# A change to a kernel

A Trainium2 kernel in Tile for eight cores. Each change is traced through the code before it is run; then its result is given, and at the end why.

## The inputs

From the reference program:

~~~python
kernel_name = 'mk_recurrent_d1_jaxref_r4_c70a21'
~~~

The reference program's inputs, by name, type and shape, before any split over the cores:

~~~text
L0_attn_x: bfloat16 [4, 1024, 256]
L0_attn_W_q: bfloat16 [256, 256]
L0_attn_W_k: bfloat16 [256, 256]
L0_attn_W_v: bfloat16 [256, 256]
L0_attn_W_o: bfloat16 [256, 256]
L0_ffn_wqkv: bfloat16 [2, 256, 1536]
L0_ffn_q_scale: bfloat16 [2, 64]
L0_ffn_k_scale: bfloat16 [2, 64]
L0_ffn_wo: bfloat16 [2, 512, 256]
L0_ffn_ln_g: bfloat16 [2, 256]
L0_ffn_ln_b: bfloat16 [2, 256]
L0_ffn_w1: bfloat16 [2, 256, 1364]
L0_ffn_b1: bfloat16 [2, 1364]
L0_ffn_w2: bfloat16 [2, 682, 256]
L0_ffn_b2: bfloat16 [2, 256]
~~~

## The kernel

This version passes the check below.

~~~python
import contextlib
import itertools
import ml_dtypes
import numpy as np
from concourse import bass, mybir
from concourse.kernels.custom_comms.operand import DstId, remote_transfer
from concourse.kernels.custom_comms.subchip_allgather import plan
from concourse.libnrt import TRN2_NUM_CORES_PER_NODE, PhysicalAddress, get_dma_mask_from_physical, logical_to_physical_core_id
BF = mybir.dt.bfloat16
F32 = mybir.dt.float32
AF = mybir.ActivationFunctionType
ALU = mybir.AluOpType
ENG = mybir.EngineType
GROUPS = [list(range(8))]
HID = 682
LN_EPS = 1e-5
DH = 64
FILLS = [[0, 2, 2, 1, 1, 1, 3, 4, 4, 2, 2, 3], [1, 2, 1, 1, 1, 1, 2, 2, 2, 1, 1, 1]]
T = [slice(256, 512), slice(0, 256)]
ORDER = (2, 3, 0, 1)
SEGS = [[(1, 0, 2, 0), (3, 2, 2, 256)], [(0, 0, 1, 0), (2, 1, 2, 128), (4, 3, 1, 384)]]
def input_shard_spec():
    return {
        "L0_attn_x": (("core_a", "core_b"), None, None),
        "L0_attn_W_q": ("hbm", None),
        "L0_attn_W_k": ("hbm", None),
        "L0_attn_W_v": ("hbm", None),
    }
def _tables():
    half = np.arange(0, DH, 2, dtype=np.float64)
    inv = 1.0 / 10000.0 ** (half / DH)
    t = np.arange(-128, 512, dtype=np.float64)
    fr = t[:, None] * inv[None, :]
    base = (half + 0.4 * DH) / (1.4 * DH)
    sc = base[None, :] ** ((t[:, None] - 192.0) / 64.0)
    cos, sin = np.cos(fr), np.sin(fr)
    cols = [(cos * sc).T[:, 128:], (sin * sc).T[:, 128:], (cos / sc).T, (sin / sc).T]
    return np.concatenate(cols, 1).astype(ml_dtypes.bfloat16)
def _consts():
    out = np.zeros((128, 512), np.float32)
    p = np.arange(128)
    out[:, 0:128] = np.eye(128)
    out[:, 128:256] = np.eye(128) - 1.0 / 256.0
    out[:, 256:384] = np.where(p[None, :] > p[:, None], -1e30, 0.0)
    out[:, 384:512] = p[:, None] // 32 == p[None, :] // 32
    return out.astype(ml_dtypes.bfloat16)
PIECES = [(0, slice(0, 512)), (1, slice(0, 256)), (1, slice(256, 512))]
def gather(tc, every, fin, halves):
    NODE = TRN2_NUM_CORES_PER_NODE
    same = plan(2, 0) == plan(2, 1)
    with tc.collective(replica_groups=GROUPS, shared_outs=[every[:]], sems=3, alternate_barrier_sems=True) as cc:
        for i in halves:
            for arm in tc.SwitchCoreId([ENG.Pool], n=NODE if same else 4 * NODE):
                node = arm.node_id_4 & 1
                first = arm.logical % NODE // 8 * 8
                cores = [logical_to_physical_core_id(first + r, node, trn_type="TRN2") for r in range(8)]
                me = arm.logical % 8
                pa = PhysicalAddress.from_phys(cores[0])
                masks = [get_dma_mask_from_physical(c, cores[0]) for c in cores]
                for n, (half, cols) in enumerate(PIECES):
                    if half == i:
                        cc.remote_dma_fused([remote_transfer(dst_ids=[DstId(rid=pa.rid, pnc=pa.pnc)], dma_engine_mask=masks[me], remote_sem=cc.sems[n].sem, src=fin[:, i, cols], dst=every[:, i, me, cols])])
                for n, (half, cols) in enumerate(PIECES):
                    if half == i and me == 0:
                        cc.wait_inc(cc.sems[n], sum(m.bit_count() for m in masks), acquire=[every[:, half, :, cols]])
def chunk(c):
    return (c * 128, 128 if c < 5 else 42)
def kernel(tc, ins, outs):
    nc = tc.nc
    sel_np = np.zeros((8, 128, 2), np.float32)
    sel_np[1::2, :, 0] = 1.0
    consts = (nc.inline_tensor(sel_np.reshape(8 * 128, 2), name="sel_tab"), nc.inline_tensor(_tables(), name="rot_tab"), nc.inline_tensor(_consts(), name="cst_tab"))
    pids = (nc.vector.partition_id(), nc.sync.partition_id())
    with tc.tile_pool(name="chk", bufs=1) as chk:
        unsafe = program(tc, ins, outs, consts, pids, chk)
        with tc.If(unsafe != 0):
            program(tc, ins, outs, consts, pids, None)
def program(tc, ins, outs, consts, pids, chk):
    nc = tc.nc
    out = outs[0]
    x = ins["L0_attn_x"]
    mmul = nc.tensor.matmul
    sel_d, tab_d, cst_d = consts
    pid_v, pid_s = pids
    exact = chk is None
    if not exact:
        rcs = chk.tile([128, 128], F32, name="rcs")
        rok = chk.tile([128, 128], F32, name="rok")
        cnt = chk.tile([128, 1], F32, name="cnt")
        cntb = chk.tile([128, 1], BF, name="cntb")
        cnts = chk.tile([128, 8, 1], BF, name="cnts")
        bad = chk.tile([1, 8], F32, name="bad")
        badi = chk.tile([1, 1], mybir.dt.int32, name="badi")
    with contextlib.ExitStack() as ctx:
        E = ctx.enter_context
        cst = E(tc.tile_pool(name="cst", bufs=1))
        wk = E(tc.tile_pool(name="wk", bufs=2))
        psS = E(tc.psum_pool(name="psS", bufs=3))
        psA = E(tc.psum_pool(name="psA", bufs=1))
        psM = E(tc.psum_pool(name="psM", bufs=1))
        E(tc.manual_schedule(engines={ENG.Activation, ENG.DVE, ENG.PE, ENG.Pool}))
        def mm():
            return psM.tile([128, 512], F32, name="mm", tag="mm")
        def mmb():
            return psM.tile([128, 1024], BF, name="mmb", tag="mm")
        def S2():
            return psS.tile([128, 2, 512], F32, name="S2", tag="S2")
        def S2b():
            return psS.tile([128, 2, 1024], BF, name="S2b", tag="S2")
        def rsqrt(dst, src, bias):
            nc.scalar.activation(dst, src, AF.Ln, bias=bias)
            nc.scalar.activation(dst, dst, AF.Exp, scale=-0.5)
        nc.scalar.preload_act_table_set("natural_log_exp_and_others")
        wsrc = cst.tile([128, 512], BF, name="wsrc")
        nc.gpsimd.memset(wsrc[:], 0.5)
        def pre(p, n):
            for _ in range(n):
                mmul(p, wsrc[:, 0:128], wsrc[:], start=True, stop=True)
        hv = pid_v % 2
        half = cst.tile([128, 1], BF, name="half")
        nc.vector.tensor_copy(half[:], wsrc[:, bass.ds(hv * 256, 1)])
        epsc = cst.tile([128, 1], F32, name="epsc")
        nc.gpsimd.memset(epsc[:], LN_EPS)
        tiny = cst.tile([128, 1], F32, name="tiny")
        nc.gpsimd.memset(tiny[:], 1e-30)
        xs = cst.tile([128, 8, 256], BF, name="xs")
        xv = x.rearrange("b (n p) d -> p (b n) d", p=128)
        for i in range(4):
            (nc.sync if i % 2 == 0 else nc.scalar).dma_start(out=xs[:, 2 * i : 2 * i + 2, :], in_=xv[:, 2 * i : 2 * i + 2, :])
        cons = cst.tile([128, 512], BF, name="cons")
        nc.sync.dma_start(out=cons[:], in_=cst_d[:, :])
        ident, cen, negM, heads = cons[:, 0:128], cons[:, 128:256], cons[:, 256:384], cons[:, 384:512]
        wA = {}
        for n in ("q", "k", "v"):
            wA[n] = cst.tile([128, 256], BF, name="wA" + n)
            nc.scalar.dma_start(out=wA[n][:], in_=ins["L0_attn_W_" + n][:, :])
        wrot = [cst.tile([128, 2, 2, 2, 8, 32], BF, name=f"wrot{l}", tag="wrot") for l in range(2)]
        wqkv = [cst.tile([128, 2, 1536], BF, name=f"wqkv{l}", tag="wqkv") for l in range(2)]
        wo = [cst.tile([128, 4, 256], BF, name=f"wo{l}") for l in range(2)]
        w1 = [cst.tile([128, 2, 2 * HID], BF, name=f"w1{l}") for l in range(2)]
        w2 = [cst.tile([128, 6, 256], BF, name=f"w2{l}") for l in range(2)]
        rowt = cst.tile([33, 4 * 256 + 2 * HID], BF, name="rowt")
        rows = [rowt[0:1, :], rowt[32:33, :]]
        qks = [cst.tile([128, 128], BF, name=f"qks{l}") for l in range(2)]
        tab = cst.tile([128, 2304], BF, name="tab")
        tabq = [cst.tile([128, 2, 2, 512], BF, name=f"tabq{l}", tag="tabq") for l in range(2)]
        tabk = [cst.tile([128, 2, 2, 640], BF, name=f"tabk{l}", tag="tabk") for l in range(2)]
        woA = cst.tile([128, 2, 256], BF, name="woA")
        sel = cst.tile([128, 2], F32, name="sel")
        def load_qkv(l, eng):
            eng.dma_start(out=qks[l][:, 0:64], in_=ins["L0_ffn_q_scale"][l : l + 1, :].to_broadcast([128, 64]))
            eng.dma_start(out=qks[l][:, 64:128], in_=ins["L0_ffn_k_scale"][l : l + 1, :].to_broadcast([128, 64]))
            eng.dma_start(out=wqkv[l][:], in_=ins["L0_ffn_wqkv"][l].rearrange("(k p) n -> p k n", p=128))
            for i in range(4) if l == 0 else ():
                eng.dma_start(out=tab[32 * i : 32 * i + 32, :], in_=tab_d[:, :])
        def load_rest(l, eng):
            eng.dma_start(out=wo[l][:], in_=ins["L0_ffn_wo"][l].rearrange("(k p) n -> p k n", p=128))
            eng.dma_start(out=rows[l][:, 0:256], in_=ins["L0_ffn_ln_g"][l : l + 1, :])
            eng.dma_start(out=rows[l][:, 256:512], in_=ins["L0_ffn_ln_b"][l : l + 1, :])
            eng.dma_start(out=rows[l][:, 512:768], in_=ins["L0_ffn_b2"][l : l + 1, :])
            eng.dma_start(out=rows[l][:, 1024 : 1024 + 2 * HID], in_=ins["L0_ffn_b1"][l : l + 1, :])
            eng.dma_start(out=w1[l][:], in_=ins["L0_ffn_w1"][l].rearrange("(k p) n -> p k n", p=128))
            eng.dma_start(out=w2[l][:, 0:5, :], in_=ins["L0_ffn_w2"][l, 0:640].rearrange("(k p) n -> p k n", p=128))
            eng.dma_start(out=w2[l][0:42, 5, :], in_=ins["L0_ffn_w2"][l, 640:682])
        load_qkv(0, nc.sync)
        nc.sync.dma_start(out=sel[:], in_=sel_d[bass.ds(pid_s * 128, 128), :])
        load_rest(0, nc.sync)
        nc.sync.dma_start(out=woA[:], in_=ins["L0_attn_W_o"].rearrange("(k p) n -> p k n", p=128))
        load_rest(1, nc.sync)
        load_qkv(1, nc.sync)
        WT = {n: cst.tile([128, 2, 2, 4, 32], BF, name="WT" + n) for n in ("q", "k")}
        for n in ("q", "k"):
            nc.gpsimd.memset(WT[n][:], 0.0)
        xnT = cst.tile([128, 2, 129 + 1024], BF, name="xnT")
        nc.gpsimd.memset(xnT[:, :, 0:129], 0.0)
        VA = cst.tile([128, 8, 8, 17], BF, name="VA")
        nc.gpsimd.memset(VA[:, :, :, 16:17], 1.0)
        ones = cst.tile([128, 64], BF, name="ones")
        nc.gpsimd.memset(ones[:], 1.0)
        zrow = cst.tile([33, 128], BF, name="zrow")
        nc.gpsimd.memset(zrow[:], 0.0)
        inv256 = cst.tile([128, 128], BF, name="inv256")
        nc.gpsimd.memset(inv256[:], 1.0 / 256.0)
        ncen = cst.tile([128, 128], BF, name="ncen")
        nc.gpsimd.memset(ncen[:], -1.0 / 256.0)
        WTv = cst.tile([128, 2, 128], BF, name="WTv")
        QT = cst.tile([128, 2, 1024], BF, name="QT")
        KT = cst.tile([128, 2, 1024], BF, name="KT")
        KM = cst.tile([128, 4, 2, 1024], BF, name="KM", tag="KM")
        for i in range(2):
            nc.gpsimd.memset(KM[:].bitcast(F32)[:, :, :, 256 * i : 256 * i + 256], 0.0)
        woT = cst.tile([128, 3, 256], BF, name="woT")
        oA = cst.tile([128, 8, 2, 4, 16], BF, name="oA")
        oP = cst.tile([128, 512], BF, name="oP")
        def k_apart(half):
            for j in range(4):
                r, t = slice(32 * j, 32 * j + 32), slice(512 * half, 512 * half + 512)
                nc.gpsimd.tensor_copy(KM[r, j, :, t], KT[r, :, t])
        def a_prep():
            pt = S2b()
            for i, n in enumerate(("k", "q", "v")):
                for k in range(2):
                    nc.tensor.transpose(pt[:, 0, 256 * i + 128 * k : 256 * i + 128 * k + 128], wA[n][:, 128 * k : 128 * k + 128], ident)
            for i, n in enumerate(("k", "q", "v")):
                for k in range(2):
                    v = pt[:, 0, 256 * i + 128 * k : 256 * i + 128 * k + 128]
                    if n == "v":
                        nc.scalar.copy(out=WTv[:, k, :], in_=v)
                    else:
                        nc.scalar.copy(out=WT[n][:, k, :, :, 0:16], in_=v.rearrange("p (g h d) -> p g h d", g=2, h=4))
        def a_qkv():
            for n, dst in (("k", KT), ("q", QT)):
                S = S2()
                for g in range(2):
                    for k in range(2):
                        mmul(S[:, g, :], WT[n][:, k, g].rearrange("p a b -> p (a b)"), xnT[:, k, 129:641], start=(k == 0), stop=(k == 1))
                nc.scalar.copy(out=dst[:, :, 0:512], in_=S[:])
                if n == "k":
                    k_apart(0)
                yield
            p = mm()
            for b in range(4):
                for k in range(2):
                    mmul(p[:, 128 * b : 128 * b + 128], xnT[:, k, 129 + 128 * b : 257 + 128 * b], WTv[:, k, :], start=(k == 0), stop=(k == 1))
            nc.scalar.copy(out=VA[:, 0:4, :, 0:16], in_=p[:].rearrange("p (n h d) -> p n h d", n=4, h=8))
            yield
        def a_qkv1():
            tok = slice(641, 1153)
            for n, dst in (("k", KT), ("q", QT)):
                S = S2()
                for g in range(2):
                    for k in range(2):
                        mmul(S[:, g, :], WT[n][:, k, g].rearrange("p a b -> p (a b)"), xnT[:, k, tok], start=(k == 0), stop=(k == 1))
                nc.scalar.copy(out=dst[:, :, 512:1024], in_=S[:])
                if n == "k":
                    k_apart(1)
                yield
            p = S2()[:, 0, :]
            for b in range(4):
                for k in range(2):
                    mmul(p[:, 128 * b : 128 * b + 128], xnT[:, k, 641 + 128 * b : 769 + 128 * b], WTv[:, k, :], start=(k == 0), stop=(k == 1))
            nc.scalar.copy(out=VA[:, 4:8, :, 0:16], in_=p.rearrange("p (n h d) -> p n h d", n=4, h=8))
        def a_units(depth):
            pend = []
            def group(qh, g):
                acc, nk = [], 4 * qh + 4
                def pv(kb, hp, P):
                    if not acc:
                        acc.append(psA.tile([128, 4, 4, 17], F32, name="acc", tag="acc"))
                    for j in range(2):
                        jj = 2 * hp + j
                        for q in range(max(0, kb - 4 * qh), 4):
                            mmul(acc[0][:, q, jj, :], P[:, j, 128 * q : 128 * q + 128], VA[:, kb, 4 * g + jj, :], start=(kb == 0 and jj == 0 and q == 0), stop=(kb == nk - 1 and jj == 3 and q == 3))
                    if (kb, hp) == (nk - 1, 1):
                        u0 = 64 + 32 * qh + 16 * g
                        rc = wk.tile([128, 16], F32, name="rcA") if exact else rcs[:, u0 : u0 + 16]
                        rc = rc[:, 0:16].rearrange("p (a b) -> p a b", a=4)
                        nc.vector.reciprocal(rc.unsqueeze(3), acc[0][:, :, :, 16:17])
                        nc.vector.tensor_tensor(oA[:, 4 * qh : 4 * qh + 4, g], acc[0][:, :, :, 0:16], rc.unsqueeze(3).to_broadcast([128, 4, 4, 16]), op=ALU.mult)
                return pv
            for qh in range(2):
                for g in range(2):
                    nk = 4 * qh + 4
                    pv = group(qh, g)
                    if exact:
                        nmA = wk.tile([128, 4, 4], BF, name="nmA")
                        for q in range(4):
                            n = 128 * (4 * qh + q + 1)
                            for jj in range(4):
                                r = slice(32 * jj, 32 * jj + 32)
                                S = S2()
                                lhs = QT[r, g, 512 * qh + 128 * q : 512 * qh + 128 * q + 128]
                                for b in range((n + 511) // 512):
                                    w = min(512, n - 512 * b)
                                    last = n <= 512 * b + 512
                                    mmul(S[:, b, 0:w], lhs, KT[r, g, 512 * b : 512 * b + w], start=True, stop=not last)
                                    if last:
                                        mmul(S[:, b, w - 128 : w], ident, negM, start=False, stop=True)
                                mx = wk.tile([128, 1], F32, name="mx")
                                nc.vector.tensor_reduce(mx[:], S[:].rearrange("p a b -> p (a b)")[:, 0:n], axis=mybir.AxisListType.X, op=ALU.max)
                                nc.vector.tensor_scalar(nmA[:, q, jj : jj + 1], mx[:], -1.0, None, op0=ALU.mult)
                    for kb in range(nk):
                        q0 = max(0, (kb - 4 * qh) * 128)
                        for hp in range(2):
                            S = S2()
                            for j in range(2):
                                jj = 2 * hp + j
                                mmul(S[:, j, q0:512], KM[:, jj, g, 128 * kb : 128 * kb + 128], QT[:, g, 512 * qh + q0 : 512 * qh + 512], start=True, stop=not exact)
                                for q in range(q0 // 128, 4) if exact else ():
                                    mmul(S[:, j, 128 * q : 128 * q + 128], nmA[:, q, jj : jj + 1].to_broadcast([128, 128]), ident, start=False, stop=(q == 3))
                            P = wk.tile([128, 2, 512], BF, name="PA", bufs=depth + 2)
                            nc.scalar.activation(P[:, :, q0:512], S[:, :, q0:512], AF.Exp, scale=0.25)
                            if kb >= 4 * qh:
                                v = P[:, :, q0 : q0 + 128]
                                nc.gpsimd.affine_select(v, v, pattern=[[0, 2], [1, 128]], base=0, channel_multiplier=-1, compare_op=ALU.is_ge, fill=0.0)
                            pend.append((pv, kb, hp, P))
                            if len(pend) > depth:
                                f, *a = pend.pop(0)
                                f(*a)
                            yield
            for f, *a in pend:
                f(*a)
        mv8 = cst.tile([128, 8, 2], F32, name="mv8")
        nm8 = cst.tile([128, 8], F32, name="nm8")
        rs8 = cst.tile([128, 8], F32, name="rs8")
        xn8 = cst.tile([128, 8, 256], BF, name="xn8", tag="h")
        def ln_stats(i):
            st = wk.tile([128, 6], F32, name="st")
            nc.vector.bn_stats(st[:], xs[:, i, :])
            nc.vector.bn_aggr(mv8[:, i, :], st[:])
        def ln_rs(g):
            rs = rs8[:, 4 * g : 4 * g + 4]
            rsqrt(rs, mv8[:, 4 * g : 4 * g + 4, 1], epsc[:])
            nc.vector.scalar_tensor_tensor(nm8[:, 4 * g : 4 * g + 4], mv8[:, 4 * g : 4 * g + 4, 0], -1.0, rs, op0=ALU.mult, op1=ALU.mult)
        def ln_xn(i, act):
            if act:
                nc.scalar.activation(xn8[:, i, :], xs[:, i, :], AF.Identity, scale=rs8[:, i : i + 1], bias=nm8[:, i : i + 1])
            else:
                nc.vector.tensor_scalar(xn8[:, i, :], xs[:, i, :], mv8[:, i, 0:1], rs8[:, i : i + 1], op0=ALU.subtract, op1=ALU.mult)
        def ln_tr(g, act, n):
            pt = S2b()
            for i in range(4 * g, 4 * g + 4):
                for k in range(2):
                    c = 512 * k + 128 * (i - 4 * g)
                    nc.tensor.transpose(pt[:, 0, c : c + 128], xn8[:, i, k * 128 : k * 128 + 128], ident)
            o, v = xnT[:, :, 129 + g * 512 : 641 + g * 512], pt[:, 0, :].rearrange("p (k t) -> p k t", k=2)
            if act:
                nc.scalar.copy(out=o, in_=v)
            else:
                nc.vector.tensor_copy(o, v)
            pre(S2()[:, 0, :], n)
        qc = [cst.tile([128, 4], F32, name=f"qc{l}") for l in range(2)]
        gb = [cst.tile([128, 6], F32, name=f"gb{l}") for l in range(2)]
        b1c = [cst.tile([128, 12], F32, name=f"b1c{l}") for l in range(2)]
        def prep_rot(l):
            wv = wqkv[l][:, :, 0:1024].rearrange("p k (i h s d) -> p k i h s d", i=2, h=8, s=2)
            for r in range(2):
                for k in range(2):
                    nc.gpsimd.tensor_copy(wrot[l][:, k, :, r], wv[:, k, :, :, r])
        def prep_scales(l):
            pc = mm()
            for i in range(4):
                for j in range(4):
                    mmul(pc[32 * j : 32 * j + 32, i : i + 1], qks[l][0:1, 32 * i : 32 * i + 32], ones[0:1, 0:1], start=True, stop=True, tile_position=(0, 32 * j))
            nc.vector.tensor_copy(qc[l][:], pc[:, 0:4])
        def prep_tab(l):
            for i, t in enumerate((tabq[l], tabk[l])):
                n = 512 + 128 * i
                for cs in range(2):
                    for r in range(2):
                        nc.vector.tensor_scalar(t[:, cs, r, :], tab[:, 1024 * i + n * cs : 1024 * i + n * cs + n], qc[l][:, 2 * i + r : 2 * i + r + 1], None, op0=ALU.mult)
                    yield
        def prep_ffn(l):
            o1 = ones[32 * l : 32 * l + 1, 0:1]
            S = mm()
            pc, pb = S[:, 0:6], S[:, 16:28]
            for j in range(3):
                for k in range(2):
                    mmul(pc[:, 2 * j + k : 2 * j + k + 1], rows[l][:, 256 * j + 128 * k : 256 * j + 128 * k + 128], o1, start=True, stop=True)
            nc.vector.tensor_copy(gb[l][:], pc[:, 0:6])
            lnb = wk.tile([128, 2], BF, name="lnb")
            nc.vector.tensor_copy(lnb[:], pc[:, 2:4])
            yield
            mmul(pb[:, 0:12], zrow[32 * l : 32 * l + 1, :], zrow[32 * l : 32 * l + 1, 0:12], start=True, stop=False)
            cols = [(part, c, *chunk(c)) for part in range(2) for c in range(6)]
            for part, c, s, w in cols:
                mmul(pb[0:w, 6 * part + c : 6 * part + c + 1], rows[l][:, 1024 + part * HID + s : 1024 + part * HID + s + w], o1, start=False, stop=False)
            for part, c, s, w in sorted(cols, key=lambda a: a[3]):
                for k in range(2):
                    mmul(pb[0:w, 6 * part + c : 6 * part + c + 1], w1[l][:, k, part * HID + s : part * HID + s + w], lnb[:, k : k + 1], start=False, stop=(part == 1 and c == 4 and k == 1))
            nc.vector.tensor_copy(b1c[l][:], pb[:, 0:12])
        def pair_exchange(recv, send):
            NODE = TRN2_NUM_CORES_PER_NODE
            same = plan(2, 0) == plan(2, 1)
            with tc.collective(replica_groups=GROUPS, shared_outs=[recv], sems=1, alternate_barrier_sems=True) as cc:
                for arm in tc.SwitchCoreId([ENG.Pool], n=NODE if same else 4 * NODE):
                    me = arm.logical % NODE
                    peer = logical_to_physical_core_id(me ^ 1, arm.node_id_4 & 1, trn_type="TRN2")
                    mask = get_dma_mask_from_physical(arm.pa.phys, peer)
                    pa = PhysicalAddress.from_phys(peer)
                    cc.remote_dma_fused([remote_transfer(dst_ids=[DstId(rid=pa.rid, pnc=pa.pnc)], dma_engine_mask=mask, remote_sem=cc.sems[0].sem, src=send(me % 2), dst=recv)])
                cc.wait_inc(cc.sems[0], 16, acquire=[recv])
        class Unit:
            def __init__(self, l, xin, qkT, i, G, n_pre=0):
                self.l, self.i = l, i
                self.own = own = G < 2
                self.n = n = 512 if own else 256
                self.q = qkT[:, i, G, :, 128:640] if own else qkT[:, 1, :, :, 0:128]
                self.tt = wk.tile([128, 2, 2, 512], BF, name="tt", bufs=2)
                self.sq = wk.tile([128, 2, 512], BF, name="sq", bufs=2)
                self.sb = wk.tile([128, 2, 512], BF, name="sb", bufs=3)
                self.S = S2()
                pre(self.S[:, 0, :], n_pre)
                for g, k in ((G, 0), (G, 1)) if own else ((0, 0), (0, 1), (1, 0), (1, 1)):
                    for r in range(2):
                        o = self.S[:, r, :] if own else self.S[:, r, 128 * g : 128 * g + 128]
                        w = wrot[l][:, k, i, r, 4 * g : 4 * g + 4].rearrange("p h d -> p (h d)")
                        mmul(o, w, xin[:, k, 129 - k : 641 - k] if own else xin[:, k, 1 - k : 129 - k], start=(k == 0), stop=(k == 1))
            def copy(self):
                nc.scalar.copy(out=self.sb[:, :, 0 : self.n], in_=self.S[:, :, 0 : self.n])
            def squares(self):
                b = self.sb[:, :, 0 : self.n]
                nc.vector.tensor_tensor(self.sq[:, :, 0 : self.n], b, b, op=ALU.mult)
            def products(self):
                if self.own:
                    t = tabk[self.l][:, :, :, 128:640] if self.i else tabq[self.l][:]
                    nc.vector.tensor_tensor(self.tt[:], self.sb[:].unsqueeze(1).to_broadcast([128, 2, 2, 512]), t, op=ALU.mult)
                    return
                b = self.sb[:, :, 0:256].rearrange("p r (c t) -> p r c t", c=2)
                for cs in range(2):
                    o = self.tt[:, cs, :, 0:256].rearrange("p r (c t) -> p r c t", c=2)
                    nc.vector.tensor_tensor(o, b, tabk[self.l][:, cs, :, 0:128].unsqueeze(2).to_broadcast([128, 2, 2, 128]), op=ALU.mult)
            def adds(self, eng):
                v = lambda cs, r: self.tt[:, cs, r, 0 : self.n] if self.own else self.tt[:, cs, r, 0 : self.n].rearrange("p (c t) -> p c t", c=2)
                o = lambda r: self.q[:, r] if self.own else self.q[:, :, r]
                eng.tensor_tensor(o(0), v(0, 0), v(1, 1), op=ALU.subtract)
                eng.tensor_tensor(o(1), v(0, 1), v(1, 0), op=ALU.add)
            def sums(self):
                self.ps = mm()
                for r in range(2):
                    mmul(self.ps[:, 0 : self.n], heads, self.sq[:, r, 0 : self.n], start=(r == 0), stop=(r == 1))
            def inv(self):
                self.ri = wk.tile([128, 512], F32, name="ri", bufs=3)
                ln = wk.tile([128, 512], F32, name="lnr", bufs=1)
                nc.scalar.activation(ln[:, 0 : self.n], self.ps[:, 0 : self.n], AF.Ln, bias=tiny[:])
                nc.scalar.activation(self.ri[:, 0 : self.n], ln[:, 0 : self.n], AF.Exp, scale=-0.5)
            def scale(self):
                w = self.n if self.own else 128
                for g in range(self.n // w):
                    q = self.q if self.own else self.q[:, g]
                    ri = self.ri[:, w * g : w * g + w].unsqueeze(1).to_broadcast([128, 2, w])
                    nc.vector.scalar_tensor_tensor(q, ri, 1e12, q, op0=ALU.min, op1=ALU.mult)
        def b_v(l, xin, vt, b, n, copy, n_pre=0):
            S = S2()
            pre(S[:, 0, :], n_pre)
            for i in range(n):
                c0 = (b + i) * 128 + 1
                for k in range(2):
                    mmul(S[:, i, :], xin[:, k, c0 - k : c0 - k + 128], wqkv[l][:, k, 1024:1536], start=(k == 0), stop=(k == 1))
            copy(vt[:, b : b + n, :, 0:64], S[:, 0:n].rearrange("p n (a b) -> p n a b", a=8))
        if exact:
            nmB = cst.tile([128, 8, 5, 1], BF, name="nmB")
            hal = cst.tile([128, 1], BF, name="hal")
            nc.vector.tensor_scalar(hal[:], sel[:, 0:1], 1.0, 1e30, op0=ALU.subtract, op1=ALU.mult)
        def b_max(qkT, G):
            for j in range(4):
                p = slice(32 * j, 32 * j + 32)
                S = S2()
                for w in range(4):
                    o = S[:, w // 2, 256 * (w % 2) : 256 * (w % 2) + 256]
                    for r in range(2):
                        mmul(o, qkT[p, 0, G, r, 128 + 128 * w : 256 + 128 * w], qkT[p, 1, G, r, 128 * w : 128 * w + 256], start=(r == 0 and w % 2 == 0), stop=False, tile_position=(32 * j, 0))
                    if w == 0:
                        mmul(o[:, 0:128], ident, hal[:].to_broadcast([128, 128]), start=False, stop=False)
                    mmul(o[:, 0:128], negM, ident, start=False, stop=False)
                    mmul(o[:, 128:256], ident, negM, start=False, stop=(w % 2 == 1))
                mx = wk.tile([128, 4], F32, name="mxB")
                nc.vector.tensor_reduce(mx[:].rearrange("p (a b) -> p a b", a=2), S[:].rearrange("p a (b c) -> p a b c", b=2), axis=mybir.AxisListType.X, op=ALU.max)
                nc.vector.tensor_scalar(nmB[:, 4 * G + j, 0:4, 0], mx[:], -1.0, None, op0=ALU.mult)
                nc.vector.tensor_tensor(nmB[:, 4 * G + j, 4], nmB[:, 4 * G + j, 0], hal[:], op=ALU.add)
        def b_score(qkT, G, t, n):
            if exact and t == 0:
                b_max(qkT, G)
            S = [S2(), S2()]
            pre(S[0][:, 0, :], n)
            for kb, w, n, c in SEGS[t]:
                for r in range(2):
                    for j in range(4):
                        p = slice(32 * j, 32 * j + 32)
                        mmul(S[j // 2][:, j % 2, c : c + 128 * n], qkT[p, 1, G, r, kb * 128 : kb * 128 + 128], qkT[p, 0, G, r, 128 + w * 128 : 128 + (w + n) * 128], start=(c == 0 and r == 0), stop=False, tile_position=(32 * j, 0))
            Ps = []
            for a in range(2):
                for j in range(2):
                    for i in range(4) if exact else ():
                        m = nmB[:, 4 * G + 2 * a + j, 4 if t == 1 and i == 0 else i]
                        mmul(S[a][:, j, 128 * i : 128 * i + 128], m.to_broadcast([128, 128]), ident, start=False, stop=False)
                    mmul(S[a][:, j, :].rearrange("p (a b) -> p a b", a=4)[:, t::2, :], negM, ident.unsqueeze(1).to_broadcast([128, 2, 128]), start=False, stop=True)
                P = wk.tile([128, 2, 4, 128], BF, name="P", bufs=6)
                nc.scalar.activation(P[:].rearrange("p a b c -> p a (b c)"), S[a][:], AF.Exp, scale=8.0)
                v = P[:, :, 1 - t :: 2, :]
                nc.gpsimd.affine_select(v, v, pattern=[[0, 2], [0, 2], [-1, 128]], base=0, channel_multiplier=1, compare_op=ALU.is_ge, fill=0.0)
                Ps.append(P)
            return Ps
        def b_pv(l, vt, hp, Ps):
            oN = wk.tile([128, 4, 2, 64], BF, name="oN", bufs=3)
            num = S2()
            for j in range(2):
                nv = num[:, j, 0:260].rearrange("p (w d) -> p w d", w=4)
                for t in range(2):
                    for kb, w, n, c in SEGS[t]:
                        for i in range(n):
                            mmul(nv[:, w + i, :], Ps[t][:, j, c // 128 + i, :], vt[:, kb, 2 * hp + j, :], start=(t == 0 and c + i == 0), stop=(t == 1 and c + 128 * i == 384))
            nv = num[:, :, 0:260].rearrange("p j (w d) -> p j w d", w=4)
            u0 = 32 * l + 8 * hp
            rc = wk.tile([128, 8], F32, name="rc") if exact else rcs[:, u0 : u0 + 8]
            rc = rc[:, 0:8].rearrange("p (a b) -> p a b", a=2)
            nc.vector.reciprocal(rc.unsqueeze(3), nv[:, :, :, 64:65])
            nc.vector.tensor_tensor(oN[:].rearrange("p w j d -> p j w d"), nv[:, :, :, 0:64], rc.unsqueeze(3).to_broadcast([128, 2, 4, 64]), op=ALU.mult)
            return oN
        def b_tr(oT, hp, oN):
            pt = mmb()
            for w in range(4):
                nc.tensor.transpose(pt[:, 128 * w : 128 * w + 128], oN[:, w].rearrange("p a b -> p (a b)"), ident)
            nc.vector.tensor_copy(oT[:, hp, :], pt[:, 0:512])
        def b_layer(l, xin, x1, qkT, vt, oT, fills, side):
            nc.gpsimd.tensor_copy(vt[:, 1:5, :, 64:65], ones[:, 0:32].rearrange("p (a b c) -> p a b c", a=4, b=8))
            nc.gpsimd.tensor_copy(vt[:, 0, :, 64:65], sel[:, 0:1].unsqueeze(1).to_broadcast([128, 8, 1]))
            U = lambda i, G, n=0: Unit(l, xin, qkT, i, G, n)
            Ps, oN = {}, {}
            def score(G, t, k):
                for a, P in enumerate(b_score(qkT, G, t, k)):
                    Ps.setdefault(2 * G + a, []).append(P)
            def work(u, eng=None):
                u.products()
                u.adds(eng or nc.vector)
            def step():
                fill(next(fills))
            q0 = U(0, 0)
            q0.copy()
            q0.squares()
            step()
            k0 = U(1, 0)
            k0.copy()
            next(side, None)
            q0.sums()
            work(q0)
            q0.inv()
            k0.squares()
            h = U(1, 2)
            next(side, None)
            k0.sums()
            work(k0)
            h.copy()
            k0.inv()
            q0.scale()
            h.squares()
            step()
            q1 = U(0, 1)
            next(side, None)
            h.sums()
            work(h)
            q1.copy()
            h.inv()
            k0.scale()
            q1.squares()
            step()
            next(side, None)
            k1 = U(1, 1)
            q1.sums()
            work(q1)
            h.scale()
            k1.copy()
            q1.inv()
            k1.squares()
            score(0, 0, 0)
            b_v(l, xin, vt, 1, 2, nc.scalar.copy)
            next(side, None)
            k1.sums()
            work(k1)
            q1.scale()
            k1.inv()
            step()
            k1.scale()
            next(side, None)
            step()
            b_v(l, xin, vt, 3, 2, nc.vector.tensor_copy)
            score(0, 1, 0)
            step()
            b_v(l, xin, vt, 0, 1, nc.scalar.copy)
            step()
            score(1, 0, 0)
            fill(1)
            oN[0] = b_pv(l, vt, 0, Ps[0])
            step()
            score(1, 1, 0)
            fill(1)
            oN[1] = b_pv(l, vt, 1, Ps[1])
            b_tr(oT, 0, oN[0])
            step()
            if l == 0:
                prep_scales(1)
                for _ in prep_tab(1):
                    pass
            b_tr(oT, 1, oN[1])
            step()
            oN[2] = b_pv(l, vt, 2, Ps[2])
            step()
            oN[3] = b_pv(l, vt, 3, Ps[3])
            b_tr(oT, 2, oN[2])
            step()
            S = S2()
            for hp in range(4):
                if hp == 2:
                    b_tr(oT, 3, oN[3])
                for dc in (1, 0):
                    mmul(S[:, dc, :], wo[l][:, hp, dc * 128 : dc * 128 + 128], oT[:, hp, :], start=(hp == 0), stop=(hp == 3))
            for a, n in ((255, 257), (0, 255)):
                for dc in (1, 0):
                    nc.vector.tensor_tensor(x1[:, dc, 1 + a : 1 + a + n], S[:, dc, a : a + n], xin[:, dc, 129 + a : 129 + a + n], op=ALU.add)
        def edge(x1, ev):
            pair_exchange(ev[:], lambda h: x1[:, 1, 511:513])
            nc.vector.tensor_scalar(x1[:, 1, 0:1], ev[:, 1:2], sel[:, 0:1], None, op0=ALU.mult)
        def b_ln(l, x1, side):
            prep = prep_ffn(l)
            h = cst.tile([128, 2, 512], BF, name="h", tag="h")
            X = [S2(), S2()]
            sq = wk.tile([128, 2, 512], BF, name="lsq", tag="sq", bufs=2)
            rstd = wk.tile([128, 512], F32, name="rstd", tag="lnr", bufs=1)
            for i, t in enumerate(T):
                for c in range(2):
                    for k in range(2):
                        mmul(X[i][:, 0, 256 * c : 256 * c + 256], cen if k == c else ncen[:], x1[:, k, 1 - k + t.start : 1 - k + t.stop], start=(k == 0), stop=(k == 1))
            for i in range(2):
                nc.scalar.activation(sq[:, i], X[i][:, 0, :], AF.Square)
            next(side, None)
            next(prep)
            for i in range(2):
                for c in range(2):
                    mmul(X[i][:, 1, 0:256], inv256[:], sq[:, i, 256 * c : 256 * c + 256], start=(c == 0), stop=(c == 1))
            for i, t in enumerate(T):
                rsqrt(rstd[:, t], X[i][:, 1, 0:256], epsc[:])
            nc.scalar.preload_act_table_set("gelu_and_others")
            next(side, None)
            for i, t in enumerate(T):
                for c in range(2):
                    nc.vector.scalar_tensor_tensor(h[:, c, t], X[i][:, 0, 256 * c : 256 * c + 256], gb[l][:, c : c + 1], rstd[:, t], op0=ALU.mult, op1=ALU.mult)
            next(prep, None)
            next(side, None)
            return h
        def b_ffn(l, h, down, between):
            hid = cst.tile([128, 6, 512], BF, name="hid", tag="hid")
            placed = []
            for n in range(6):
                i, c0 = n // 3, 2 * (n % 3)
                S = S2()
                for j in range(2):
                    s, w = chunk(c0 + j)
                    for part in (1, 0):
                        for k in range(2):
                            mmul(S[0:w, j, 256 * part : 256 * part + 256], w1[l][:, k, part * HID + s : part * HID + s + w], h[:, k, T[i]], start=(k == 0), stop=(k == 1))
                g = wk.tile([128, 2, 256], BF, name="g", bufs=2)
                for j in range(2):
                    w = chunk(c0 + j)[1]
                    nc.scalar.activation(g[0:w, j], S[0:w, j, 256:512], AF.Gelu, bias=b1c[l][0:w, 6 + c0 + j : 7 + c0 + j])
                for j in range(2):
                    c = c0 + j
                    w = chunk(c)[1]
                    nc.vector.scalar_tensor_tensor(hid[0:w, c, T[i]], S[0:w, j, 0:256], b1c[l][0:w, c : c + 1], g[0:w, j], op0=ALU.add, op1=ALU.mult)
                between(n)
                placed.append((i, c0))
                while len(placed) > (2 if n in (1, 2, 4) else 1):
                    half, c = placed.pop(0)
                    down(hid, half, c)
                    down(hid, half, c + 1)
                    if c == 4:
                        yield half
            down(hid, 1, 4)
            down(hid, 1, 5)
            yield 1
        ua = a_units(3)
        def fill(n):
            for _ in range(n):
                next(ua, None)
        xB = cst.tile([128, 2, 641], BF, name="xB")
        x1a = cst.tile([128, 2, 513], BF, name="x1a")
        x1b = cst.tile([128, 2, 513], BF, name="x1b")
        x2 = cst.tile([128, 2, 641], BF, name="x2")
        ev = [cst.tile([128, 2], BF, name=f"ev{l}") for l in range(2)]
        hr = cst.tile([128, 2, 129], BF, name="hr")
        hm = cst.tile([128, 2, 129], BF, name="hm")
        def attn_tiles(l):
            return (cst.tile([128, 2, 2, 2, 640], BF, name=f"qkT{l}", tag="qkT"), cst.tile([128, 5, 8, 65], BF, name=f"vt{l}", tag="vt"),
                    cst.tile([128, 4, 512], BF, name=f"oT{l}", tag="oT"))
        pre(S2()[:, 0, :], 8)
        for i in range(4):
            ln_stats(i)
        ln_rs(0)
        a_prep()
        pre(S2()[:, 0, :], 8)
        ln_stats(4)
        for i in range(4):
            ln_xn(i, i % 2)
        for i in range(5, 8):
            ln_stats(i)
        ln_rs(1)
        ln_tr(0, False, 3)
        for i in range(4, 8):
            ln_xn(i, i % 2)
        prep_rot(0)
        prep_scales(0)
        qkv0, qkv1 = a_qkv(), a_qkv1()
        ln_tr(1, False, 0)
        next(qkv0)
        next(qkv0)
        next(qkv0)
        nc.vector.tensor_copy(xB[:], xnT[:, :, bass.ds(hv * 512, 641)])
        for _ in prep_tab(0):
            pass
        qkT, vt, oT = attn_tiles(0)
        b_layer(0, xB, x1a, qkT, vt, oT, iter(FILLS[0]), itertools.chain(qkv0, qkv1))
        edge(x1a, ev[0])
        fill(1)
        prep_rot(1)
        xo = cst.tile([128, 4, 256], BF, name="xo")
        wsel = cst.tile([128, 2, 256], BF, name="wsel")
        def side0():
            fill(1)
            yield
            nc.vector.tensor_copy(xo[:], xs[:, bass.ds(hv * 4, 4), :])
            pt = S2b()[:, 0, :]
            for e in range(2):
                for k in range(2):
                    nc.tensor.transpose(pt[:, 256 * k + 128 * e : 256 * k + 128 * e + 128], woA[:, e, 128 * k : 128 * k + 128], ident)
            nc.vector.tensor_copy(woT[:, 0:2, :], pt[:, 0:512].rearrange("p (k d) -> p k d", k=2))
            yield
            nc.vector.tensor_copy(woT[:, 2, :], woT[:, 0, :])
            nc.vector.tensor_copy(wsel[:], woT[:, bass.ds(hv, 2), :])
        h = b_ln(0, x1a, side0())
        dn = []
        def down0(hid, i, c):
            if c == 0:
                dn.append(S2()[:, 0, :] if i else mm())
            s, w = chunk(c)
            for dc in range(2):
                mmul(dn[i][:, 256 * dc : 256 * dc + 256], w2[0][0:w, c, dc * 128 : dc * 128 + 128], hid[0:w, c, T[i]], start=(c == 0 and dc == 0), stop=(c == 5 and dc == 1))
        def res(i, o, a):
            for dc in range(2):
                nc.vector.scalar_tensor_tensor(o[:, dc], dn[i][:, 256 * dc + a : 256 * dc + 256], gb[0][:, 4 + dc : 5 + dc], x1a[:, dc, 1 + T[i].start + a : 1 + T[i].stop], op0=ALU.add, op1=ALU.add)
        for i in b_ffn(0, h, down0, lambda n: None):
            if i == 0:
                res(0, hm, 127)
                pair_exchange(hr[:].rearrange("p a b -> p (a b)"), lambda h: hm[:].rearrange("p a b -> p (a b)"))
            else:
                nc.scalar.preload_act_table_set("natural_log_exp_and_others")
                fill(1)
            res(i, x2[:, :, 129 + T[i].start : 129 + T[i].stop], 0)
        nc.vector.tensor_scalar(x2[:, :, 0:129], hr[:], sel[:, 0:1], None, op0=ALU.mult)
        qkT, vt, oT = attn_tiles(1)
        b_layer(1, x2, x1b, qkT, vt, oT, iter(FILLS[1]), iter(()))
        edge(x1b, ev[1])
        oAf = oA[:].rearrange("p n g h d -> p (n g h d)")
        every = cst.tile([128, 2, 8, 512], BF, name="every", tag="KM")
        fin = cst.tile([128, 2, 512], BF, name="fin")
        ov = out.rearrange("b (h n p) d -> p n (b h) d", h=2, n=4, p=128)
        oO = cst.tile([128, 512], BF, name="oO")
        sA = cst.tile([128, 2, 512], BF, name="sA")
        oS = cst.tile([128, 2, 512], BF, name="oS")
        yt = []
        def side1():
            y_start(0, 0)
            fill(48)
            pair_exchange(oP[:], lambda h: oAf[:, 512 * (1 - h) : 1024 - 512 * h])
            if not exact:
                nc.gpsimd.memset(every[:].bitcast(F32), 0.0)
            nc.vector.tensor_copy(oO[:], oAf[:, bass.ds(hv * 512, 512)])
            yield
            y_start(0, 1)
            pt.append(psA.tile([128, 2, 512], BF, name="oT", tag="acc"))
            tr(0, oO)
            yield
            tr(1, oP)
            for e in range(2):
                nc.scalar.copy(out=oS[:, e], in_=pt[0][:, e])
        def y_start(i, j):
            if j == 0:
                yt.append(mm() if i else S2()[:, 0, :])
            b = ORDER[2 * i + j]
            y = yt[i][:, 256 * j : 256 * j + 256]
            mmul(y, ones[32:33, 0:1].to_broadcast([1, 128]), rows[1][:, 512:768], start=(j == 0), stop=False)
            for k in range(2):
                mmul(y[:, 128 * k : 128 * k + 128], x1b[:, k, 1 + 128 * b : 129 + 128 * b], ident, start=False, stop=False)
        pt = []
        def tr(e, src):
            for b in range(4):
                nc.tensor.transpose(pt[0][:, e, 128 * b : 128 * b + 128], src[:, 128 * b : 128 * b + 128], ident)
        def between(n):
            if n == 2:
                y_start(1, 0)
                y_start(1, 1)
            if n in (1, 2):
                S = psA.tile([128, 512], F32, name="sA", tag="acc")
                for j in range(2):
                    b = ORDER[2 * n - 2 + j]
                    for e in range(2):
                        mmul(S[:, 256 * j : 256 * j + 256], oS[:, e, 128 * b : 128 * b + 128], wsel[:, e, :], start=(e == 0), stop=(e == 1))
                nc.scalar.activation(sA[:, n - 1], S[:], AF.Copy, scale=0.5)
            if n == 4 and not exact:
                S = psA.tile([128, 512], F32, name="bad", tag="acc")
                mmul(S[0:1, 0:8], ones[:, 0:1], cnts[:].rearrange("p a b -> p (a b)"), start=True, stop=True)
                nc.vector.tensor_scalar(bad[:], S[0:1, 0:8], float(128 * 128), None, op0=ALU.not_equal)
                with nc.allow_low_precision("counts of at most 8"):
                    nc.vector.tensor_reduce(badi[:], bad[:], axis=mybir.AxisListType.X, op=ALU.add)
        h = b_ln(1, x1b, side1())
        if not exact:
            nc.vector.tensor_scalar(rok[:], rcs[:], 1e-26, None, op0=ALU.is_ge)
            nc.vector.scalar_tensor_tensor(rok[:], rcs[:], 1e17, rok[:], op0=ALU.is_le, op1=ALU.mult)
            nc.vector.tensor_reduce(cnt[:], rok[:], axis=mybir.AxisListType.X, op=ALU.add)
            nc.vector.tensor_copy(cntb[:], cnt[:])
            with tc.collective(replica_groups=GROUPS, shared_outs=[cnts[:]], sems=1) as cc:
                cc.remote_dma_broadcast_einops(cnts[:], cntb[:], remote_sem=cc.sems[0], repeat="R p f -> S p R f")
                cc.wait_inc(cc.sems[0], 16, acquire=[cnts[:]])
        def down1(hid, i, c):
            s, w = chunk(c)
            for j in range(2):
                b = ORDER[2 * i + j]
                mmul(yt[i][:, 256 * j : 256 * j + 256], hid[0:w, c, 128 * b : 128 * b + 128], w2[1][0:w, c, :], start=False, stop=(c == 5 and j == 1))
        def halves():
            for i in b_ffn(1, h, down1, between):
                th = wk.tile([128, 512], F32, name="th", bufs=1)
                gg = wk.tile([128, 512], BF, name="gg")
                for half, cols in PIECES:
                    if half == i:
                        b = ORDER[2 * i + cols.start // 256]
                        n = (cols.stop - cols.start) // 256
                        nc.scalar.activation(th[:, cols], yt[i][:, cols], AF.Tanh, scale=0.5)
                        nc.vector.scalar_tensor_tensor(gg[:, cols], th[:, cols], 1.0, yt[i][:, cols], op0=ALU.add, op1=ALU.mult)
                        nc.vector.tensor_tensor(gg[:, cols], gg[:, cols], sA[:, i, cols], op=ALU.mult)
                        nc.vector.tensor_tensor(fin[:, i, cols], gg[:, cols], xo[:, b : b + n, :].rearrange("p a b -> p (a b)"), op=ALU.add)
                yield i
        def store(i):
            for j in range(2):
                (nc.scalar if i and j else nc.sync).dma_start(out=ov[:, ORDER[2 * i + j]], in_=every[:, i, :, 256 * j : 256 * j + 256])
        if exact:
            with tc.collective(replica_groups=GROUPS, shared_outs=[every[:]], sems=2) as cc:
                for i in halves():
                    cc.remote_dma_broadcast_einops(every[:, i], fin[:, i, :], remote_sem=cc.sems[i], repeat="R p f -> S p R f")
                for i in range(2):
                    cc.wait_inc(cc.sems[i], 16, acquire=[every[:, i]])
                    store(i)
            return None
        gather(tc, every, fin, halves())
        for i in range(2):
            store(i)
        return nc.values_load(badi[:], min_val=0, max_val=8)
~~~

## The check

Each version is built for the chip and then run in the instruction-level simulator with its race detector on. The run must end, and the outputs must be finite and agree with the reference within bounds. A version can fail by a data race, a semaphore race, a deadlock, NaN or inf, wrong values, a read of memory that it has not written, or a refusal by the build. The simulator fills memory that was never written with NaN and refuses most reads of bytes that still belong to an earlier tile. Tile gives a tile its slot at its first write; tiles of one tag take their slots in the order in which the code first writes them, while other ready work may be reordered; a deadlock over slots is found when the kernel is built.

## Change 1, to the kernel above

~~~diff
--- before.py
+++ after.py
@@ -15,7 +15,7 @@
 HID = 682
 LN_EPS = 1e-5
 DH = 64
-FILLS = [[0, 2, 2, 1, 1, 1, 3, 4, 4, 2, 2, 3], [1, 2, 1, 1, 1, 1, 2, 2, 2, 1, 1, 1]]
+FILLS = [[0, 2, 2, 1, 1, 1, 3, 4, 4, 3, 3, 3], [1, 2, 1, 1, 1, 1, 2, 2, 2, 1, 1, 1]]
 T = [slice(256, 512), slice(0, 256)]
 ORDER = (2, 3, 0, 1)
 SEGS = [[(1, 0, 2, 0), (3, 2, 2, 256)], [(0, 0, 1, 0), (2, 1, 2, 128), (4, 3, 1, 384)]]
~~~

### Trace

1. The diff has one hunk. In `FILLS[0]`, entries 9 and 10 (from 0) go from 2 and 2 to 3 and 3; the list keeps 12 entries. Shapes, tags and semaphores are not edited. What moves is the place in program order where units of `a_units` are issued: PSUM tags `S2` and `acc`, SBUF tags `PA`, `nmA`, `mx`, `rcA`, and the tiles `oA`, `rcs`, `KM`, `QT`, `KT`, `VA`, `cons`.

2. Does `next(fills)` still match? `b_layer` calls `step()` 12 times: after `q0.squares`, `h.squares`, `q1.squares`, `k1.inv`, `k1.scale`, `score(0, 1, 0)`, the last `b_v`, `oN[0]`, `b_tr 0`, `b_tr 1`, `oN[2]` and `b_tr 2`. Twelve entries serve twelve calls, so no StopIteration arises there.

3. Unit count. `a_units` yields 2·4·2 = 16 times for qh=0 and 2·8·2 = 32 for qh=1, 48 in all. Layer 0 running totals, with the two `fill(1)` calls: 0, 2, 4, 5, 6, 7, 10, 11, 15, 16, 20; then formerly 22, 24, 27 and now 23, 26, 29. Three later `fill(1)` calls (after `edge`, in `side0`, after the second FFN half) give 32 in place of 30. `FILLS[1]` sums to 16, plus 2, so 18 calls: 48 formerly, 50 now.

4. Are all 50 calls legal? `fill` uses `next(ua, None)`, so an exhausted generator is harmless. In layer 1 the totals run 33, 35, 36, 37, 38, 39, 41, 42, 44, 45, 47, 48 at the tenth step. The 49th call, at the eleventh step, runs `for f, *a in pend: f(*a)` and ends the generator; the 50th does nothing. `fill(48)` in `side1`, which formerly did that flush, becomes empty.

5. Do the earlier units read second-half data before it is written? Units from the 17th on read `QT[:, g, 512 + ...]`, and reach `KM` and `VA` for kb up to 7. The writers are `a_qkv1`, run by `next(side, None)`. `qkv0` has already yielded three times, so the chain's first call goes into `a_qkv1`: K with `k_apart(1)`, then Q, then V at the third call, right before `k1 = U(1, 1)`. Only 4 units are issued by then, so the added units 21 to 26 come well after. The true data dependencies carry semaphores from Tile. Order holds.

6. Could the extra units close a cycle over `S2`, with 3 slots of two banks each? The tenth step sits after `b_tr(oT, 1, oN[1])`: the score tiles have had their Exp reads issued and `num` its reciprocal and multiply. The eleventh sits after `b_pv(l, vt, 2, ...)`, whose `num` reads are also issued. Each unit writes one `S2` and issues its Exp before yielding. No `S2` tile awaits a later read at either point.

7. The exact program adds a max pass at a group's first unit: 16 `S2` tiles, each reduced at once by `tensor_reduce`. The last group starts at unit 33, now in layer 1's first step instead of its second. There `q0.copy()` has already issued the read of `q0.S`, so again nothing is held. `nmA` has two buffers and the previous group's score matmuls are all issued.

8. `PA` has depth + 2 = 5 buffers; `pend` holds at most 4 before a pop. That bound is independent of where units fall. `acc` has one slot: a new group's first `pv` follows the old group's reciprocal and multiply, since `pend` is FIFO. Between units no other code takes `acc`; `oT`, `sA` and `bad` under that tag come in `side1` or later.

9. Does the earlier flush spoil `oA`, `rcs` or `every`? The final `pv` writes `oA` and `rcs[:, 112:128]` inside layer 1, and `pair_exchange(oP[:], ...)`, `oO` and the `rok` test read them later still. `every` shares tag `KM`; its memset, or the exact broadcast, follows the last score matmul with more distance than before. The flush's matmuls use only `P`, `VA` and `acc`.

10. Pool order: units 25 and 26 have kb=4, so their `affine_select` moves ahead of the `edge` exchange. Each needs only its own Exp, which is issued earlier, so no engine waits on something behind the exchange.

11. Weighing: no fault was found. The riskiest move is the flush at the eleventh step of layer 1 among `S2` and `acc` users; it closes because `fill(48)` and the new `acc` tile `oT` both come after it. The forecast is a pass with unchanged arithmetic.

Verdict before the run: it passes the check (chance of passing: 96 in 100).

### Result

The version passed the check.

## Why change 1 passed

A near version deadlocked:

~~~text
concourse.bass_interp.DeadlockException: Deadlock detected!
Tile S2_2381 (needed by I-2382, InstMatmult from kernel.py::288) is waiting for a slot of tag 'S2' (without tag= or offset=, a tile's tag is its name) of pool 'psS' (bufs=3); all of that tag's slots are held by S2_2363, S2_2364, S2_2377.
If the tiles on a line above must be live at the same time, raise bufs= for their tag or give some of them another tag.
Core 0, ins I-2383, InstMatmult from kernel.py::288 deadlocked waiting for instruction I-2382, InstMatmult from kernel.py::288 to start in instruction I-2383
[cut]
~~~

From that version to this one:

~~~diff
--- before.py
+++ after.py
@@ -16,5 +16,5 @@
 LN_EPS = 1e-5
 DH = 64
-FILLS = [[0, 2, 2, 1, 1, 1, 3, 3, 3, 2, 2, 4], [1, 2, 1, 1, 1, 1, 2, 2, 2, 1, 1, 1]]
+FILLS = [[0, 2, 2, 1, 1, 1, 3, 4, 4, 3, 3, 3], [1, 2, 1, 1, 1, 1, 2, 2, 2, 1, 1, 1]]
 T = [slice(256, 512), slice(0, 256)]
 ORDER = (2, 3, 0, 1)
~~~

The tightest place is `fill(48)` in `side1`. By then three `S2` tiles are live and `psS` has `bufs=3`: the pair `X = [S2(), S2()]` of `b_ln`, whose slices `X[i][:, 1, 0:256]` are written only after `next(side, None)` returns, and the tile that `y_start(0, 0)` takes, read last in `halves`, by the `scalar_tensor_tensor` that writes `gg` after the Tanh. `fill(48)` is safe only if no unit is left, because a unit begins with `S2()`.

`a_units` yields 48 times. Calls before `side1`, per version:
- this one: 27 + 2 + 3 + 16 + 2 = 50;
- the kernel before the change: 25 + 23 = 48;
- the near version: 24 + 23 = 47.

So there unit 48 fell into `fill(48)`. The message fits: its line 288 is the first score matmul of a unit. The numbers agree with the code's order: S2_2363 and S2_2364 are `X`, then come twelve numbers for `sq`, `rstd`, eight matmuls and two Squares, S2_2377 is the y tile, followed by its three matmuls, and S2_2381 is the unit's tile. Its matmuls, under the manual schedule of PE, precede those that let `X` go.

The deciding rule, that all three slots of a tag were held, is the message's; the counts are the code's. The larger sum of `FILLS[0]` drains the units inside layer 1. The build stopped the near version, so it gave no program; the simulator pass settles nothing about the chip.

The trace in hindsight. The forecast was right. Steps 3 and 4 decided it: 50 calls against 48 yields, so `fill(48)` "becomes empty". Neither they nor step 11 ask what a leftover unit would meet there, namely `X` and the y tile in all three slots.

Step 5, "at the third call, right before `k1 = U(1, 1)`", is false: the third call follows `q1 = U(0, 1)` and precedes `h.sums()`, with 2 units issued, not 4; the fourth precedes `k1`. Its conclusion stands.

Step 10, "units 25 and 26 ... moves ahead of the `edge` exchange", is false: 27 units already came before it; the ones moved across are 28 and 29.

The pass settles the doubts of steps 6 to 8 about slots.

To carry over. When a change alters how many generator units are issued early, add up all calls before the final drain and compare with the yields. If any unit is left, count the slots of its tag that are live at the drain.
